# A change to a kernel

A Trainium2 kernel in Tile for eight cores. Each change is traced through the code before it is run; then its result is given, and at the end why.

## The inputs

From the reference program:

~~~python
kernel_name = 'mk_early_fusion_d1_tok_img2048_r4_7557e0'
~~~

The reference program's inputs, by name, type and shape, before any split over the cores:

~~~text
x: bfloat16 [64, 64, 64, 2]
txt: bfloat16 [64, 77, 512]
L0_tok_A: bfloat16 [64, 64, 64, 2]
L0_tok_B: bfloat16 [64, 64, 2]
L0_tok_log_dt: bfloat16 [64, 1]
L0_attn_w_qkv: bfloat16 [768, 512]
L0_attn_b_qkv: bfloat16 [768]
L0_attn_w_out: bfloat16 [512, 512]
L0_attn_b_out: bfloat16 [512]
L0_ffn_weight: bfloat16 [512, 512]
L0_ffn_bias: bfloat16 [512]
~~~

## The kernel

This version passes the check below. Parts that the changes do not touch are left out, as marked.

~~~python
from concourse import mybir
from concourse.masks import make_identity
from concourse.kernels.custom_comms.mesh import tile_mesh_alltoall_device
F32 = mybir.dt.float32
BF16 = mybir.dt.bfloat16
ALU = mybir.AluOpType
ACTF = mybir.ActivationFunctionType
AX = mybir.AxisListType
NC = 8
HL = 8
NB = 8
D = 512
ST = 64
SX = 77
S = ST + SX
NTXT = NB * SX
TXT_TILES = [(0, 128), (128, 128), (256, 128), (384, 128), (512, 104)]
GROUPS = [list(range(NC))]
def input_shard_spec():
    c = ("core_a", "core_b", "hbm")
    return {
        "x": (None, c, None, None),
        "txt": (c, None, None),
# ... lines 24 to 27 left out
def kernel(tc, ins, outs):
    nc = tc.nc
    out = outs[0][:, :, :]
    ins = {k: v[tuple([slice(None)] * len(v.shape))] for k, v in ins.items()}
    V, A, G, PE, SY = nc.vector, nc.scalar, nc.gpsimd, nc.tensor, nc.sync
    from contextlib import ExitStack
    with ExitStack() as ctx:
        ctx.enter_context(nc.allow_non_contiguous_dma(reason="small strided loads"))
        ctx.enter_context(nc.allow_low_precision(reason="bf16 operands of fp32 accumulations"))
        cst = ctx.enter_context(tc.sbuf_pool(name="cst", bufs=1))
        wk = ctx.enter_context(tc.sbuf_pool(name="wk", bufs=2))
        big = ctx.enter_context(tc.sbuf_pool(name="big", bufs=1))
        mm = ctx.enter_context(tc.psum_pool(name="mm", bufs=2))
        sh = ctx.enter_context(tc.sbuf_pool(name="sh", bufs=1))
        early = ExitStack()
        tk = early.enter_context(tc.sbuf_pool(name="tk", bufs=1))
        warm = cst.tile([128, 1], F32, name="warm")
        V.memset(warm[:], 0.0)
        A.activation(warm[:], warm[:], ACTF.Exp)
        ldt = cst.tile([128, HL], BF16, name="ldt")
        SY.dma_start(out=ldt[:], in_=ins["L0_tok_log_dt"].rearrange("h o -> o h").broadcast_to([128, HL]))
        Araw = tk.tile([128, HL, ST, 2], BF16, name="Araw")
        a_src = ins["L0_tok_A"].rearrange("h i j c -> i h j c")
        SY.dma_start(out=Araw[0:64], in_=a_src)
        SY.dma_start(out=Araw[64:128], in_=a_src)
        Braw = tk.tile([HL, ST, 2], BF16, name="Braw")
        SY.dma_start(out=Braw[:], in_=ins["L0_tok_B"])
        Craw = tk.tile([64, HL, ST, 2], BF16, name="Craw")
        A.dma_start(out=Craw[:], in_=ins["x"])
        txt = []
        tflat = ins["txt"].rearrange("b t d -> (b t) d")
        for k, (o, n) in enumerate(TXT_TILES):
            t = big.tile([128, D], BF16, name=f"txt{k}")
            SY.dma_start(out=t[:n], in_=tflat[o:o + n])
            txt.append(t)
        wq = sh.tile([128, 6, D], BF16, name="wq", offset=0)
        A.dma_start(out=wq[:], in_=ins["L0_attn_w_qkv"].rearrange("(m p) d -> p m d", p=128))
        wf = sh.tile([128, 4, D], BF16, name="wf", offset=6144)
        SY.dma_start(out=wf[:], in_=ins["L0_ffn_weight"].rearrange("(m p) d -> p m d", p=128))
        wo = sh.tile([128, 4, D], BF16, name="wo", offset=10240)
        SY.dma_start(out=wo[:], in_=ins["L0_attn_w_out"].rearrange("(m p) d -> p m d", p=128))
        bq = cst.tile([128, 6], BF16, name="bq")
        bsrc = ins["L0_attn_b_qkv"]
        for j in range(4):
            for pr in range(2):
                SY.dma_start(out=bq[32 * j:32 * j + 32, pr:4:2],
                             in_=bsrc[0:512].rearrange("(h j p r) -> j p r h", h=2, j=4, p=2)[j, pr])
        SY.dma_start(out=bq[:, 4:6], in_=bsrc[512:768].rearrange("(m p) -> p m", p=128))
        bvx = cst.tile([128, 2, 2], BF16, name="bvx")
        for j in range(4):
            for par in range(2):
                r0 = 32 * j + 16 * par
                SY.dma_start(out=bvx[r0:r0 + 16, :, 0], in_=bsrc[640:768].rearrange("(h j d) -> j d h", h=2, d=16)[j])
        brow = cst.tile([1, 2, D], BF16, name="brow")
        SY.dma_start(out=brow[:, 0, :], in_=ins["L0_attn_b_out"].unsqueeze(0))
        SY.dma_start(out=brow[:, 1, :], in_=ins["L0_ffn_bias"].unsqueeze(0))
        idb = cst.tile([128, 128], BF16, name="idb")
        make_identity(nc, idb[:])
# ... lines 86 to 89 left out
        ones1 = cst.tile([1, 128], BF16, name="ones1")
        V.memset(ones1[:], 1.0)
        with tc.psum_pool(name="tokp", bufs=1) as tp:
            dt = cst.tile([128, HL], F32, name="dt")
            A.activation(dt[:], ldt[:], ACTF.Exp)
            sgf = cst.tile([128, HL], F32, name="sgf")
            V.tensor_scalar(sgf[:], dt[:], 0.5, None, op0=ALU.mult)
# ... lines 97 to 100 left out
            for k, e in ((0, V), (1, G)):
                e.tensor_tensor(sI[k][:], idb[:].unsqueeze(1).to_broadcast([128, HL, 128]),
                                shl[:, k, :].unsqueeze(2).to_broadcast([128, HL, 128]), op=ALU.mult)
            Ab = tk.tile([128, HL, 128], BF16, name="Ab")
            V.tensor_copy(Ab[0:64, :, 0:64], Araw[0:64, :, :, 0])
            A.mul(Ab[0:64, :, 64:128], Araw[0:64, :, :, 1], -1.0)
            V.tensor_copy(Ab[64:128, :, 0:64], Araw[64:128, :, :, 1])
            A.copy(Ab[64:128, :, 64:128], Araw[64:128, :, :, 0])
# ... lines 109 to 112 left out
            def mmq(ps, pairs, start):
                n = len(pairs)
                for q in range(4):
                    for j, (l, r) in enumerate(pairs):
                        PE.matmul(ps[:, q, :], l(q), r(q), start=(start and q == 0 and j == 0),
                                  stop=(j == n - 1), skip_group_check=True)
# ... lines 119 to 122 left out
            for k in range(2):
                scaled(k, 0)
                gateA = A.copy(GTb[:, 4 * k:4 * k + 4, :], WTp[k][:])
                gate = V.tensor_copy(Gb[:, 4 * k:4 * k + 4, :], Wp[k][:])
            Bre = tk.tile([HL, 2, ST], BF16, name="Bre")
            V.tensor_copy(Bre[:], Braw[:].rearrange("h n c -> h c n"))
            bps = mm.tile([128, HL], BF16, name="bps", tag="mm")
            PE.transpose(bps[:], Bre[:].rearrange("h c n -> h (c n)"), idb[:HL, :HL])
            Bv = tk.tile([128, HL], BF16, name="Bv")
            V.tensor_copy(Bv[:], bps[:])
            Cre = tk.tile([64, HL, 2, ST], BF16, name="Cre")
            G.tensor_copy(Cre[:, :, 0, :], Craw[:, :, :, 0])
            G.tensor_scalar(Cre[:, :, 1, :], Craw[:, :, :, 1], -1.0, None, op0=ALU.mult)
            CT = tk.tile([128, HL, NC, 4, NB], BF16, name="CT")
            cps = mm.tile([128, HL, 64], BF16, name="cps", tag="mm")
            for h in range(HL):
                PE.transpose(cps[:, h, :], Cre[:, h, :, :].rearrange("p c n -> p (c n)"), idb[:64, :64])
            A.copy(CT[:, :, :, 0, :].rearrange("p h r c -> p (h r) c"),
                   cps[:].rearrange("p h (r c) -> p (h r) c", c=NB))
            def square(src, srcT, nm):
                Hb = tk.tile([128, HL, 128], BF16, name=f"{nm}b")
                HTb = tk.tile([128, HL, 128], BF16, name=f"{nm}Tb")
                for k in range(2):
                    h0 = 4 * k
                    p1 = tp.tile([128, 4, 128], F32, name="hp", tag="th", bufs=2)
                    mmq(p1, [(lambda q: srcT[:, h0 + q, :], lambda q: src[:, h0 + q, :])], True)
                    V.tensor_copy(Hb[:, h0:h0 + 4, :], p1[:])
                    p2 = tp.tile([128, 4, 128], F32, name="hp", tag="th", bufs=2)
                    mmq(p2, [(lambda q: src[:, h0 + q, :], lambda q: srcT[:, h0 + q, :])], True)
                    A.copy(HTb[:, h0:h0 + 4, :], p2[:])
                return Hb, HTb
            def times(Fb, FTb, Hb, HTb):
                for k in range(2):
                    h0 = 4 * k
                    mmq(Wp[k], [(lambda q: FTb[:, h0 + q, :], lambda q: Hb[:, h0 + q, :]),
                                (lambda q: idb[:], lambda q: Hb[:, h0 + q, :])], False)
                    mmq(WTp[k], [(lambda q: Fb[:, h0 + q, :], lambda q: HTb[:, h0 + q, :]),
                                 (lambda q: idb[:], lambda q: HTb[:, h0 + q, :])], False)
            H1, H1T = square(Gb, GTb, "H1")
            for k in range(2):
                scaled(k, 1)
            times(Gb, GTb, H1, H1T)
            H2, H2T = square(H1, H1T, "H2")
            Fb = tk.tile([128, HL, 128], BF16, name="Fb")
            FTb = tk.tile([128, HL, 128], BF16, name="FTb")
            for k in range(2):
                V.tensor_copy(Fb[:, 4 * k:4 * k + 4, :], Wp[k][:])
                A.copy(FTb[:, 4 * k:4 * k + 4, :], WTp[k][:])
            times(Fb, FTb, H2, H2T)
            Xb = tk.tile([128, HL, 128], BF16, name="Xb")
            kS = tk.tile([128, NC, 4, NB, HL], BF16, name="kS")
            def kblock(i):
                kp = tp.tile([128, HL, NC, NB], F32, name="kp", tag="th", bufs=2)
                for h in range(HL):
                    PE.matmul(kp[:, h], Xb[:, h, :], CT[:, h, :, i, :], start=h == 0, stop=True, skip_group_check=True)
                if i == 3:
                    V.tensor_copy(kS[:, 0:4, i].rearrange("p r c h -> p h r c"), kp[:, :, 0:4])
                    A.copy(kS[:, 4:8, i].rearrange("p r c h -> p h r c"), kp[:, :, 4:8])
                else:
                    (A.copy)(kS[:, :, i].rearrange("p r c h -> p h r c"), kp[:])
            for j in range(8):
                Wb = tk.tile([128, HL, 128], BF16, name="Wb", tag="Wb", bufs=2)
                WTs = tk.tile([128, HL, 128], BF16, name="WTs", tag="WTs", bufs=2)
                for k in range(2):
                    h0 = 4 * k
                    V.tensor_copy(Wb[:, h0:h0 + 4, :], Wp[k][:])
                    if j < 7:
                        A.mul(WTs[:, h0:h0 + 4, :], WTp[k][:], float(2 ** j))
                        mmq(Wp[k], [(lambda q: WTs[:, h0 + q, :], lambda q: Wb[:, h0 + q, :])], False)
                        if j < 6:
                            mmq(WTp[k], [(lambda q: Wb[:, h0 + q, :], lambda q: WTs[:, h0 + q, :])], False)
                if j == 0:
                    xp = tp.tile([128, HL], F32, name="xp0", tag="th", bufs=2)
                    for h in range(HL):
                        PE.matmul(xp[:, h:h + 1], WTs[:, h, :], Bv[:, h:h + 1], start=h == 0, stop=True, skip_group_check=True)
                    x0 = tk.tile([128, HL], F32, name="x0")
                    V.tensor_tensor(x0[:], xp[:], Bv[:], op=ALU.add)
                    V.tensor_tensor(Xb[:, :, 0], x0[:], dt[:], op=ALU.mult)
                if j < 7:
                    L = 2 ** j
                    xp = tp.tile([128, HL, L], F32, name="xp", tag="th", bufs=2)
                    for h in range(HL):
                        PE.matmul(xp[:, h, :], WTs[:, h, :], Xb[:, h, 0:L], start=h == 0, stop=True, skip_group_check=True)
                    V.scalar_tensor_tensor(Xb[:, :, L:2 * L], xp[:], 2.0, Xb[:, :, 0:L], op0=ALU.mult, op1=ALU.add)
                else:
                    kblock(0)
                    for i in range(3):
                        for k in range(2):
                            xp = tp.tile([128, 4, NC, NB], F32, name="cp", tag="th", bufs=2)
                            for q in range(4):
                                PE.matmul(xp[:, q], Wb[:, 4 * k + q, :], CT[:, 4 * k + q, :, i, :], start=q == 0, stop=True, skip_group_check=True)
                            V.scalar_tensor_tensor(CT[:, 4 * k:4 * k + 4, :, i + 1, :], xp[:], 256.0,
                                                   CT[:, 4 * k:4 * k + 4, :, i, :], op0=ALU.mult, op1=ALU.add)
                        kblock(i + 1)
        recv = tk.tile([128, NC, 4, NB, HL], BF16, name="recv")
        tile_mesh_alltoall_device(tc, recv[:].rearrange("p r i c h -> p r (i c h)"),
                                  kS[:].rearrange("p r i c h -> p r (i c h)"), replica_groups=GROUPS)
# ... lines 220 to 226 stand in the diff
            V.bn_aggr(mv[:n], st[:n])
            ve = wk.tile([128, 1], F32, name="ve", tag="ve", bufs=4)
            V.tensor_scalar(ve[:n], mv[:n, 1:2], 1e-5, None, op0=ALU.add)
            rs = wk.tile([128, 1], F32, name="rs", tag="rs", bufs=4)
# ... lines 231 to 239 stand in the diff
            ps = layernorm_T(txt[k][:n], n, V, mm.tile([128, 4, 128], BF16, name="lnps", tag="mm"))
            A.copy(xTx[:, :, o:o + n], ps[:, :, :n])
        wqT = big.tile([128, 4, 768], BF16, name="wqT")
        woT = big.tile([128, 4, D], BF16, name="woT")
        wfT = big.tile([128, 4, D], BF16, name="wfT")
        flips = [0]
        def wtrans(src, dst, nm):
            for m in range(nm):
                ps = mm.tile([128, 4, 128], BF16, name="wps", tag="mm")
                for kc in range(4):
                    PE.transpose(ps[:, kc, :], src[:, m, kc * 128:(kc + 1) * 128], idb[:])
                cp = A.copy
                if nm == 6 and m < 4:
                    for gg in range(2):
                        g = 2 * m + gg
                        d4 = dst[:, :, 0:512].rearrange("p k (h q j r) -> p k h q j r", h=2, q=2, j=4)[:, :, g // 4, :, g % 4]
                        cp(d4, ps[:, :, gg * 64:gg * 64 + 64].rearrange("p k (q r) -> p k q r", q=2))
                else:
                    cp(dst[:, :, m * 128:(m + 1) * 128], ps[:])
                flips[0] ^= 1
        wtrans(wq, wqT, 6)
        bqf = cst.tile([128, 6], F32, name="bqf")
        V.tensor_copy(bqf[:], bq[:])
        Sk = cst.tile([128, 8, 2, 16], BF16, name="Sk")
        G.tensor_copy(Sk[:], idb[:].rearrange("p (g d) -> p g d", d=16).unsqueeze(2).to_broadcast([128, 8, 2, 16]))
        pmask = cst.tile([128, 2], F32, name="pmask")
        V.tensor_reduce(pmask[:], id32[:].rearrange("p (j r d) -> p r j d", r=2, d=16), axis=AX.XY, op=ALU.add)
        rmask = cst.tile([128, 4, 2], F32, name="rmask")
        V.tensor_reduce(rmask[:], id32[:].rearrange("p (q r t) -> p q r t", r=2, t=16)[:, :, :, 0:13], axis=AX.X, op=ALU.add)
        rmb = cst.tile([128, 4, 2], BF16, name="rmb")
        V.tensor_copy(rmb[:], rmask[:])
        qT = big.tile([128, 4, NB, S], BF16, name="qT")
        kb_t = sh.tile([128, NB * ST], BF16, name="kb_t", offset=34912)
        kb_x = sh.tile([128, NTXT], BF16, name="kb_x", offset=33664)
        kzt = big.tile([128, 2, NB, 2, ST], BF16, name="kzt")
        kzx = big.tile([128, 2, NB, 2, 64], BF16, name="kzx")
        kzr = big.tile([128, 2, NB, 2, 16], BF16, name="kzr")
        G.memset(kzr[:], 0.0)
        Vt = big.tile([128, NB, 8, 2, 16], BF16, name="Vt")
        Vx = big.tile([128, NB, 8, 2, 16], BF16, name="Vx")
        Vr = big.tile([128, NB, 8, 2, 16], BF16, name="Vr")
# ... lines 281 to 310 stand in the diff
        def any_bank(nm, half):
            banks[0] += 1
# ... lines 313 to 319 stand in the diff
            for b in range(4):
                for kc in range(4):
                    for r in range(2):
                        PE.matmul(ps[64 * r:64 * r + 64, b].rearrange("p g d -> p (g d)"), lhs(kc, b0 + b), wqT[:, kc, 640:768],
                                  start=kc == 0 and b == 0, stop=kc == 3, skip_group_check=True)
            for par in range(2):
# ... lines 326 to 334 stand in the diff
        G.memset(xTr[:], 0.0)
        for r in range(2):
            G.tensor_copy(xTr[:, :, :, r, 0:13], xTx[:, :, 0:NTXT].rearrange("p k (b t) -> p k b t", t=SX)[:, :, :, 64:77])
        for s in range(2):
            ps = mm.tile([128, 8, 16], F32, name="vrp", tag="mm")
            for bqi in range(4):
                b = 4 * s + bqi
                for kc in range(4):
                    PE.matmul(ps[32 * bqi:32 * bqi + 32].rearrange("p g d -> p (g d)"),
                              xTr[:, kc, b].rearrange("p r t -> p (r t)"),
                              wqT[:, kc, 640:768], start=kc == 0, stop=kc == 3)
            vrs = wk.tile([128, 8, 16], BF16, name="vrs", tag="vrs", bufs=2)
            A.copy(vrs[:], ps[:])
            for par in range(2):
                G.tensor_tensor(Vr[:, 4 * s:4 * s + 4, :, par, :], vrs[:].unsqueeze(1).to_broadcast([128, 4, 8, 16]),
                                rmb[:, :, par].unsqueeze(2).unsqueeze(3).to_broadcast([128, 4, 8, 16]), op=ALU.mult)
        wsum = cst.tile([128, 1], F32, name="wsum")
        V.tensor_reduce(wsum[:], wf[:].rearrange("p m d -> p (m d)"), axis=AX.X, op=ALU.add, apply_absolute_value=True)
        ones32 = cst.tile([128, 128], F32, name="ones32")
        V.memset(ones32[:], 1.0)
        sps = mm.tile([128, 1], F32, name="sps", tag="mm")
        PE.matmul(sps[:], ones32[:], wsum[:], start=True, stop=True)
        scale = cst.tile([128, 1], F32, name="scale")
        V.tensor_scalar(scale[:], sps[:], 1.0 / (D * D), None, op0=ALU.mult)
        thr = cst.tile([128, 2], F32, name="thr")
        V.tensor_scalar(thr[:, 0:1], scale[:], 1e-10, 0.5, op0=ALU.add, op1=ALU.mult)
        V.tensor_scalar(thr[:, 1:2], scale[:], 1e-10, -0.5, op0=ALU.add, op1=ALU.mult)
        wneg = sh.tile([128, 4, D], BF16, name="wneg", offset=14336)
        V.tensor_scalar(wneg[:], wf[:], thr[:, 1:2], None, op0=ALU.is_lt)
        wt = sh.tile([128, 4, D], BF16, name="wt", offset=18432)
        V.tensor_scalar(wt[:], wf[:], thr[:, 0:1], None, op0=ALU.is_gt)
        for m in range(4):
            G.tensor_tensor(wt[:, m], wt[:, m], wneg[:, m], op=ALU.subtract)
        wop = sh.tile([128, 4, 2, 2, 4, 32], BF16, name="wop", offset=22528)
        for pr in range(2):
            G.tensor_copy(wop[:, :, :, pr].rearrange("p m h j r -> p (m h) j r"),
                          wo[:].rearrange("p m (h j q r) -> p (m h) q j r", h=2, j=4, q=2)[:, :, pr])
        wopv = wop[:].rearrange("p m h q j r -> p m (h q j r)")
        wtrans(wopv, woT, 4)
        wtrans(wt, wfT, 4)
        bop = mm.tile([1, D], F32, name="bop", tag="mm")
        for c in range(4):
            PE.matmul(bop[:], bvx[:, c // 2, 0:1], woT[:, c, :], start=c == 0, stop=c == 3)
        borow = cst.tile([1, D], BF16, name="borow")
        V.tensor_tensor(borow[:], bop[:], brow[:, 0, :], op=ALU.add)
        DS = cst.tile([128, 2, 128], BF16, name="DS")
        DSr = cst.tile([128, 4, 128], BF16, name="DSr")
        G.memset(DS[:], 0.0)
        G.memset(DSr[:], 0.0)
        for bb in range(2):
            for par in range(2):
                for rep in range(2):
                    o = bb * 16 + rep * 8 + par
                    G.memset(DS[par * 64:par * 64 + 64, bb, o:o + 103:34], 1.0)
                    for q in (bb, bb + 2):
                        G.tensor_copy(DSr[:, q, o:o + 103:34], rmask[:, q, par:par + 1].to_broadcast([128, 4]))
        Bsel = cst.tile([128, 4, 2, 8, 16], BF16, name="Bsel")
        for bb in range(2):
            G.tensor_copy(Bsel[:, :, bb], idb[:].rearrange("p (c b e m) -> p c b e m", b=2, e=2, m=8)[:, :, bb, 0].unsqueeze(3).to_broadcast([128, 4, 8, 16]))
        gated.close()
        pp = ctx.enter_context(tc.psum_pool(name="pp", bufs=1, reuse_waits="tile"))
        xTt = sh.tile([128, 4, NB * ST], BF16, name="xTt", offset=35936)
# ... lines 397 to 426 stand in the diff
                PE.matmul(o, kz[r, c // 2, b].rearrange("p r t -> p (r t)"), qT[r, c, b, :], start=i == 0, stop=True, skip_group_check=True)
            return f
        def rem_region(s, c):
            def f(j, o, i):
                r = slice(32 * j, 32 * j + 32)
                for bqi in range(4):
                    b = 4 * s + bqi
                    PE.matmul(o[32 * bqi:32 * bqi + 32], kzr[r, c // 2, b].rearrange("p r t -> p (r t)"), qT[r, c, b, :],
                              start=i == 0, stop=True, skip_group_check=True)
            return f
        sends = []
        def post(t, m, is_tok):
            if is_tok:
                n = 128
                cols = lambda c: aT[:, c, 2 * m:2 * m + 2].rearrange("p b s -> p (b s)")
# ... lines 442 to 539 stand in the diff
~~~

## The check

Each version is built for the chip and then run in the instruction-level simulator with its race detector on. The run must end, and the outputs must be finite and agree with the reference within bounds. A version can fail by a data race, a semaphore race, a deadlock, NaN or inf, wrong values, a read of memory that it has not written, or a refusal by the build. The simulator fills memory that was never written with NaN and refuses most reads of bytes that still belong to an earlier tile. Tile gives a tile its slot at its first write; tiles of one tag take their slots in the order in which the code first writes them, while other ready work may be reordered; a deadlock over slots is found when the kernel is built.

## Change 1, to the kernel above

~~~diff
--- before.py
+++ after.py
@@ -220,7 +220,7 @@
         gated = ExitStack()
         gated.enter_context(tc.issue_after(gate.ins))
         gated.enter_context(tc.issue_after(gateA.ins))
-        def layernorm_T(src, n, eng, ps, dst_tag="xn"):
+        def normalise(src, n, eng):
             st = wk.tile([128, 6], F32, name="st", tag="st", bufs=4)
             V.bn_stats(st[:n], src)
             mv = wk.tile([128, 2], F32, name="mv", tag="mv", bufs=4)
@@ -231,9 +231,13 @@
             G.tensor_tensor(rs[:n], ve[:n], nhalf[:n], op=ALU.pow)
             xn = wk.tile([128, D], BF16, name="xn", tag="xn", bufs=3)
             eng.tensor_scalar(xn[:n], src, mv[:n, 0:1], rs[:n], op0=ALU.subtract, op1=ALU.mult)
+            return xn
+        def transposed(xn, n, ps):
             for kc in range(4):
                 PE.transpose(ps[:, kc, :n], xn[:n, kc * 128:(kc + 1) * 128], idb[:n, :n])
             return ps
+        def layernorm_T(src, n, eng, ps):
+            return transposed(normalise(src, n, eng), n, ps)
         xTx = sh.tile([128, 4, NTXT + 8], BF16, name="xTx", offset=26624)
         G.memset(xTx[:, :, NTXT:], 0.0)
         for k, (o, n) in enumerate(TXT_TILES):
@@ -281,30 +285,37 @@
         G.memset(Vt[:], 0.0)
         G.memset(Vx[:], 0.0)
         def qkv(xT, segs, q_out, kb, kz_out, bank, qeng):
-            for (o, n, b0, nbt) in segs:
-                for c in range(4):
-                    ps = bank("qps")
-                    for kc in range(4):
-                        PE.matmul(ps[:, :n], wqT[:, kc, c * 128:(c + 1) * 128], xT(kc, o, n), start=kc == 0, stop=kc == 3)
-                    t = n // nbt
-                    if qeng[c] == "A":
-                        A.activation(q_out(c, b0, nbt), ps[:, :n].rearrange("p (b t) -> p b t", t=t), ACTF.Identity, bias=bqf[:, c:c + 1])
-                    else:
-                        V.tensor_scalar(q_out(c, b0, nbt), ps[:, :n].rearrange("p (b t) -> p b t", t=t), bqf[:, c:c + 1], None, op0=ALU.add)
+            def q_unit(o, n, b0, nbt, c):
+                ps = bank("qps")
+                for kc in range(4):
+                    PE.matmul(ps[:, :n], wqT[:, kc, c * 128:(c + 1) * 128], xT(kc, o, n), start=kc == 0, stop=kc == 3)
+                src = ps[:, :n].rearrange("p (b t) -> p b t", t=n // nbt)
+                if qeng[c] == "A":
+                    A.activation(q_out(c, b0, nbt), src, ACTF.Identity, bias=bqf[:, c:c + 1])
+                else:
+                    V.tensor_scalar(q_out(c, b0, nbt), src, bqf[:, c:c + 1], None, op0=ALU.add)
+            def k_unit(o, n, b0, nbt):
                 ps = bank("kps")
                 for kc in range(4):
                     PE.matmul(ps[:, :n], wqT[:, kc, 512:640], xT(kc, o, n), start=kc == 0, stop=kc == 3)
                 V.tensor_scalar(kb[:, o:o + n], ps[:, :n], bqf[:, 4:5], None, op0=ALU.add)
-                for c in range(2):
-                    ps = bank("kxp")
-                    PE.matmul(ps[:, :n], Sk[:, 4 * c:4 * c + 4].rearrange("p g r d -> p (g r d)"), kb[:, o:o + n], start=True, stop=True)
-                    t = n // nbt
-                    pv = ps[:, :n].rearrange("p (b t) -> p b t", t=t)
-                    A.activation(kz_out(c, b0, nbt, 0), pv[:, :, 0:64], ACTF.Copy, scale=pmask[:, 0:1])
-                    V.tensor_scalar(kz_out(c, b0, nbt, 1), pv[:, :, 0:64], pmask[:, 1:2], None, op0=ALU.mult)
-                    if t > 64:
-                        for par in range(2):
-                            V.tensor_scalar(kzr[:, c, b0:b0 + nbt, par, 0:13], pv[:, :, 64:77], pmask[:, par:par + 1], None, op0=ALU.mult)
+            def z_unit(o, n, b0, nbt, c):
+                ps = bank("kxp")
+                PE.matmul(ps[:, :n], Sk[:, 4 * c:4 * c + 4].rearrange("p g r d -> p (g r d)"), kb[:, o:o + n], start=True, stop=True)
+                t = n // nbt
+                pv = ps[:, :n].rearrange("p (b t) -> p b t", t=t)
+                A.activation(kz_out(c, b0, nbt, 0), pv[:, :, 0:64], ACTF.Copy, scale=pmask[:, 0:1])
+                V.tensor_scalar(kz_out(c, b0, nbt, 1), pv[:, :, 0:64], pmask[:, 1:2], None, op0=ALU.mult)
+                if t > 64:
+                    for par in range(2):
+                        V.tensor_scalar(kzr[:, c, b0:b0 + nbt, par, 0:13], pv[:, :, 64:77], pmask[:, par:par + 1], None, op0=ALU.mult)
+            units = []
+            for g in segs:
+                units.append(lambda g=g: k_unit(*g))
+                units += [lambda g=g, c=c: q_unit(*g, c) for c in range(2)]
+                units += [lambda g=g, c=c: z_unit(*g, c) for c in range(2)]
+                units += [lambda g=g, c=c: q_unit(*g, c) for c in range(2, 4)]
+            return units
         def mm_bank(nm):
             return mm.tile([128, 512], F32, name=nm, tag="mm")
         banks = [0]
@@ -313,7 +324,7 @@
             if banks[0] % 2 == 0:
                 return mm_bank(nm)
             if half == 0:
-                return pp.tile([128, 512], F32, name=nm, tag="sc", bufs=3)
+                return pp.tile([128, 512], F32, name=nm, tag="sc", bufs=4)
             return pp.tile([128, 512], F32, name=nm, tag="av", bufs=2)
         def vproj(lhs, Vout, b0):
             ps = mm.tile([128, 4, 8, 16], F32, name="vps", tag="mm")
@@ -326,9 +337,10 @@
                 r = slice(par * 64, par * 64 + 64)
                 (A.copy if par else V.tensor_copy)(Vout[r, b0:b0 + 4, :, par, :].rearrange("p b g d -> p (b g) d"),
                                                    ps[r].rearrange("p b g d -> p (b g) d"))
-        qkv(lambda kc, o, n: xTx[:, kc, o:o + n], [(0, 308, 0, 4), (308, 308, 4, 4)],
+        for u in qkv(lambda kc, o, n: xTx[:, kc, o:o + n], [(0, 308, 0, 4), (308, 308, 4, 4)],
             lambda c, b0, n: qT[:, c, b0:b0 + n, ST:S], kb_x,
-            lambda c, b0, n, par: kzx[:, c, b0:b0 + n, par, :], mm_bank, "AAAA")
+            lambda c, b0, n, par: kzx[:, c, b0:b0 + n, par, :], mm_bank, "AAAA"):
+            u()
         for b0 in (0, 4):
             vproj(lambda kc, b: xTx[:, kc, b * SX:b * SX + 64], Vx, b0)
         xTr = sh.tile([128, 4, NB, 2, 16], BF16, name="xTr", offset=31616)
@@ -397,30 +409,29 @@
         rec2 = big.tile([128, 4, NB, NC, HL], BF16, name="rec2")
         for c in range(NB):
             (V.tensor_copy, G.tensor_copy, V.tensor_copy, A.copy)[c % 4](rec2[:, :, c], recv[:, :, :, c, :].rearrange("p r i h -> p i r h"))
-        def tok_half(half):
-            for m in (2 * half, 2 * half + 1):
-                ps = pp.tile([128, 4, 128], BF16, name="rps", tag="ln", bufs=1)
-                for i in range(4):
-                    PE.transpose(ps[:, i, :], rec2[:, i, 2 * m:2 * m + 2].rearrange("p c r h -> p (c r h)"), idb[:])
-                ps2 = layernorm_T(ps[:].rearrange("p i l -> p (i l)"), 128, V, pp.tile([128, 4, 128], BF16, name="lnps", tag="av", bufs=2))
-                (V.tensor_copy if m % 2 else A.copy)(xTt[:, :, m * 128:(m + 1) * 128], ps2[:])
-            qkv(lambda kc, o, n: xTt[:, kc, o:o + n], [(256 * half, 256, 4 * half, 4)],
-                lambda c, b0, n: qT[:, c, b0:b0 + n, 0:ST], kb_t,
-                lambda c, b0, n, par: kzt[:, c, b0:b0 + n, par, :], lambda nm: any_bank(nm, half), "AVAV" if half == 0 else "VVVV")
-            vproj(lambda kc, b: xTt[:, kc, b * ST:b * ST + 64], Vt, 4 * half)
+        for m in range(4):
+            ps = pp.tile([128, 4, 128], BF16, name="rps", tag="sc", bufs=4)
+            for i in range(4):
+                PE.transpose(ps[:, i, :], rec2[:, i, 2 * m:2 * m + 2].rearrange("p c r h -> p (c r h)"), idb[:])
+            ps2 = layernorm_T(ps[:].rearrange("p i l -> p (i l)"), 128, V, pp.tile([128, 4, 128], BF16, name="lnps", tag="av", bufs=2))
+            (V.tensor_copy if m % 2 else A.copy)(xTt[:, :, m * 128:(m + 1) * 128], ps2[:])
+        def tok_qkv(half):
+            units = qkv(lambda kc, o, n: xTt[:, kc, o:o + n], [(256 * half, 256, 4 * half, 4)],
+                        lambda c, b0, n: qT[:, c, b0:b0 + n, 0:ST], kb_t,
+                        lambda c, b0, n, par: kzt[:, c, b0:b0 + n, par, :], lambda nm: any_bank(nm, half), "VAVA" if half == 0 else "VVVV")
+            units.append(lambda: vproj(lambda kc, b: xTt[:, kc, b * ST:b * ST + 64], Vt, 4 * half))
+            return units
         early.close()
         at = ctx.enter_context(tc.sbuf_pool(name="at", bufs=1, reuse_waits="tile"))
         aT = big.tile([128, 4, NB, ST], BF16, name="aT")
         exr = at.tile([128, 2, 4, 4, S], BF16, name="exr")
         every = [sh.tile([128, NC, D], BF16, name=f"ev{t}", offset=8192 * (t % 5)) for t in range(9)]
-        def scores(regions, jj, dsts):
+        def scores(regions, j, dst):
             n = len(regions)
-            sc = [pp.tile([128, 512], F32, name="sc", tag="sc", bufs=3) for _ in dsts]
+            sc = pp.tile([128, 512], F32, name="sc", tag="sc", bufs=4)
             for i, f in enumerate(regions):
-                for k in range(len(dsts)):
-                    f(jj + k, sc[k][:, i * S:(i + 1) * S], i)
-            for k, dst in enumerate(dsts):
-                A.activation(dst, sc[k][:, 0:n * S].rearrange("p (n s) -> p n s", s=S), ACTF.Exp, scale=0.25)
+                f(j, sc[:, i * S:(i + 1) * S], i)
+            A.activation(dst, sc[:, 0:n * S].rearrange("p (n s) -> p n s", s=S), ACTF.Exp, scale=0.25)
         def main_region(kz, b, c):
             def f(j, o, i):
                 r = slice(32 * j, 32 * j + 32)
@@ -442,98 +453,137 @@
             else:
                 o, n = TXT_TILES[m]
                 cols = lambda c: aTx[:, c, o:o + n]
-            ps = mm.tile([128, D], F32, name="ops", tag="mm")
-            PE.matmul(ps[:n], ones1[:, :n], borow[:], start=True, stop=False, skip_group_check=True)
-            if is_tok:
-                for i in range(4):
-                    PE.matmul(ps[:, i * 128:(i + 1) * 128], rec2[:, i, 2 * m:2 * m + 2].rearrange("p c r h -> p (c r h)"), idb[:],
-                              start=False, stop=False, skip_group_check=True)
-            else:
-                PE.matmul(ps[:n], idb[:n, :n], txt[m][:n], start=False, stop=False, skip_group_check=True)
-            for c in range(4):
-                PE.matmul(ps[:n], cols(c), woT[:, c, :], start=False, stop=c == 3, skip_group_check=True)
-            ps2 = layernorm_T(ps[:n], n, V, pp.tile([128, 4, 128], BF16, name="lnps", tag="ln", bufs=1))
-            yT = wk.tile([128, 4, 128], BF16, name="yT", tag="yT", bufs=3)
-            V.tensor_scalar(yT[:, :, :n], ps2[:, :, :n], scale[:], None, op0=ALU.mult)
-            PE.matmul(ps[:n], ones1[:, :n], brow[:, 1, :], start=False, stop=False, skip_group_check=True)
-            for c in range(4):
-                PE.matmul(ps[:n], yT[:, c, :n], wfT[:, c, :], start=False, stop=c == 3, skip_group_check=True)
-            o_t = wk.tile([128, D], BF16, name="o_t", tag="o_t", bufs=5)
-            A.copy(o_t[:n], ps[:n])
-            ev = every[t]
-            with tc.collective(replica_groups=GROUPS, shared_outs=[ev[:]], sems=1) as cc:
-                (rs,) = cc.sems
-                inc = cc.remote_dma_broadcast_einops(ev[:n], o_t[:n], remote_sem=rs, repeat="R p f -> S p R f")
-                cc.wait_inc(rs, inc, acquire=[ev[:]])
-            if is_tok:
-                for c2 in range(2):
-                    dst = out.rearrange("(r b) s d -> b s r d", r=NC)[2 * m + c2, 0:ST]
-                    SY.dma_start(out=dst, in_=ev[64 * c2:64 * c2 + 64])
-            else:
-                f = o
-                while f < o + n:
-                    b = f // SX
-                    e = min(o + n, (b + 1) * SX)
-                    dst = out.rearrange("(r b) s d -> b s r d", r=NC)[b, ST + f - b * SX:ST + e - b * SX]
-                    SY.dma_start(out=dst, in_=ev[f - o:e - o])
-                    f = e
+            st = {}
+            def proj_a():
+                ps = st["ps"] = mm.tile([128, D], F32, name="ops", tag="mm")
+                PE.matmul(ps[:n], ones1[:, :n], borow[:], start=True, stop=False, skip_group_check=True)
+                if is_tok:
+                    for i in range(4):
+                        PE.matmul(ps[:, i * 128:(i + 1) * 128], rec2[:, i, 2 * m:2 * m + 2].rearrange("p c r h -> p (c r h)"), idb[:],
+                                  start=False, stop=False, skip_group_check=True)
+                else:
+                    PE.matmul(ps[:n], idb[:n, :n], txt[m][:n], start=False, stop=False, skip_group_check=True)
+            def proj_b(cs):
+                ps = st["ps"]
+                for c in cs:
+                    PE.matmul(ps[:n], cols(c), woT[:, c, :], start=False, stop=c == 3, skip_group_check=True)
+                if cs[-1] == 3:
+                    st["xn"] = normalise(ps[:n], n, V)
+            def turn():
+                ps2 = transposed(st["xn"], n, pp.tile([128, 4, 128], BF16, name="lnps", tag="av", bufs=2))
+                yT = st["yT"] = wk.tile([128, 4, 128], BF16, name="yT", tag="yT", bufs=3)
+                V.tensor_scalar(yT[:, :, :n], ps2[:, :, :n], scale[:], None, op0=ALU.mult)
+            def ffn(cs):
+                ps, yT = st["ps"], st["yT"]
+                if cs[0] == 0:
+                    PE.matmul(ps[:n], ones1[:, :n], brow[:, 1, :], start=False, stop=False, skip_group_check=True)
+                for c in cs:
+                    PE.matmul(ps[:n], yT[:, c, :n], wfT[:, c, :], start=False, stop=c == 3, skip_group_check=True)
+                if cs[-1] == 3:
+                    send()
+            def send():
+                o_t = wk.tile([128, D], BF16, name="o_t", tag="o_t", bufs=5)
+                V.tensor_copy(o_t[:n], st["ps"][:n])
+                ev = every[t]
+                with tc.collective(replica_groups=GROUPS, shared_outs=[ev[:]], sems=1) as cc:
+                    (rs,) = cc.sems
+                    inc = cc.remote_dma_broadcast_einops(ev[:n], o_t[:n], remote_sem=rs, repeat="R p f -> S p R f")
+                    cc.wait_inc(rs, inc, acquire=[ev[:]])
+                if is_tok:
+                    for c2 in range(2):
+                        dst = out.rearrange("(r b) s d -> b s r d", r=NC)[2 * m + c2, 0:ST]
+                        SY.dma_start(out=dst, in_=ev[64 * c2:64 * c2 + 64])
+                else:
+                    f = o
+                    while f < o + n:
+                        b = f // SX
+                        e = min(o + n, (b + 1) * SX)
+                        dst = out.rearrange("(r b) s d -> b s r d", r=NC)[b, ST + f - b * SX:ST + e - b * SX]
+                        SY.dma_start(out=dst, in_=ev[f - o:e - o])
+                        f = e
+            return ([proj_a, lambda: proj_b((0, 1)), lambda: proj_b((2, 3))], [turn], [lambda: ffn((0, 1)), lambda: ffn((2, 3))])
         aTx = big.tile([128, 4, NTXT], BF16, name="aTx")
         plan = [[(True, 0), (False, 0)], [(True, 1), (False, 1)], [(True, 2), (False, 2)], [(True, 3), (False, 3), (False, 4)]]
         exd = {}
         def pair_scores(bp):
-            if bp % 2 == 0:
-                s = bp // 2
-                for jj in (0, 2):
-                    for c0 in (0, 2):
-                        scores([rem_region(s, c) for c in (c0, c0 + 1)], jj, [exr[:, s, c0:c0 + 2, j, :] for j in (jj, jj + 1)])
+            units = []
             for b in (2 * bp, 2 * bp + 1):
                 ex = exd[b] = at.tile([128, 8, 4, S], BF16, name="ex", tag="ex", bufs=4)
                 regs = [main_region(kz, b, c) for kz in (kzx, kzt) for c in range(4)]
                 for i0 in (0, 3, 6):
                     i1 = min(8, i0 + 3)
-                    for jj in (0, 2):
-                        scores(regs[i0:i1], jj, [ex[:, i0:i1, j, :] for j in (jj, jj + 1)])
+                    units += [lambda r=regs[i0:i1], j=j, d=ex[:, i0:i1, j, :]: scores(r, j, d) for j in range(4)]
+                if b % 4 == 0:
+                    s = b // 4
+                    units += [lambda c0=c0, j=j: scores([rem_region(s, c) for c in (c0, c0 + 1)], j, exr[:, s, c0:c0 + 2, j, :])
+                              for c0 in (0, 2) for j in range(4)]
+            return units
         def pair_out(bp):
             bs = (2 * bp, 2 * bp + 1)
-            den = pp.tile([128, S], F32, name="den", tag="av", bufs=2)
+            st = {}
             terms = []
             for bb, b in enumerate(bs):
                 for j in range(4):
                     terms += [(DS[:, bb, 32 * j:32 * j + 32], lambda c, b=b, j=j, tl=tl: exd[b][:, tl * 4 + c, j, :]) for tl in range(2)]
                     terms.append((DSr[:, b % 4, 32 * j:32 * j + 32], lambda c, b=b, j=j: exr[:, b // 4, c, j, :]))
-            for k, (w, x) in enumerate(terms):
-                for c in range(4):
-                    PE.matmul(den[32 * c:32 * c + 32], w, x(c), start=k == 0, stop=k == len(terms) - 1, skip_group_check=True)
-            rcp = wk.tile([128, S], BF16, name="rcp", tag="rcp", bufs=2)
-            V.reciprocal(rcp[:], den[:])
-            for bb, b in enumerate(bs):
-                s = b // 4
-                for cp in range(2):
-                    num = pp.tile([128, 2, S], F32, name="num", tag="av", bufs=2)
-                    for c2 in range(2):
-                        c = 2 * cp + c2
-                        for tl, Vb in enumerate((Vx, Vt, Vr)):
-                            for j in range(4):
-                                x = exr[:, s, c, j, :] if tl == 2 else exd[b][:, tl * 4 + c, j, :]
-                                PE.matmul(num[32 * j:32 * j + 32, c2, :], Vb[:, b, 4 * (c // 2) + j].rearrange("p r d -> p (r d)"), x,
-                                          start=tl == 0, stop=tl == 2, skip_group_check=True)
-                    nb_ = wk.tile([128, 2, S], BF16, name="nb_", tag="nb_", bufs=4)
-                    (V.tensor_copy if cp else A.copy)(nb_[:], num[:])
-                    rb = pp.tile([128, 2, S], F32, name="rb", tag="av", bufs=2)
-                    for c2 in range(2):
-                        c = 2 * cp + c2
-                        PE.matmul(rb[:, c2, :], Bsel[:, c, bb].rearrange("p m d -> p (m d)"), rcp[:],
-                                  start=True, stop=True, skip_group_check=True)
-                    V.tensor_tensor(aT[:, 2 * cp:2 * cp + 2, b, :], rb[:, :, 0:ST], nb_[:, :, 0:ST], op=ALU.mult)
-                    V.tensor_tensor(aTx[:, 2 * cp:2 * cp + 2, b * SX:(b + 1) * SX], rb[:, :, ST:S], nb_[:, :, ST:S], op=ALU.mult)
-        tok_half(0)
-        pair_scores(0)
-        tok_half(1)
-        slot = 0
-        for bp in range(4):
-            if bp < 3:
-                pair_scores(bp + 1)
-            pair_out(bp)
-            for (is_tok, m) in plan[bp]:
-                post(slot, m, is_tok)
-                slot += 1
+            def den(k0, k1):
+                if k0 == 0:
+                    st["den"] = pp.tile([128, S], F32, name="den", tag="av", bufs=2)
+                d = st["den"]
+                for k in range(k0, k1):
+                    w, x = terms[k]
+                    for c in range(4):
+                        PE.matmul(d[32 * c:32 * c + 32], w, x(c), start=k == 0, stop=k == len(terms) - 1, skip_group_check=True)
+                if k1 == len(terms):
+                    rcp = st["rcp"] = wk.tile([128, S], BF16, name="rcp", tag="rcp", bufs=2)
+                    V.reciprocal(rcp[:], d[:])
+            def num(b, cp):
+                num = pp.tile([128, 2, S], F32, name="num", tag="av", bufs=2)
+                for c2 in range(2):
+                    c = 2 * cp + c2
+                    for tl, Vb in enumerate((Vx, Vt, Vr)):
+                        for j in range(4):
+                            x = exr[:, b // 4, c, j, :] if tl == 2 else exd[b][:, tl * 4 + c, j, :]
+                            PE.matmul(num[32 * j:32 * j + 32, c2, :], Vb[:, b, 4 * (c // 2) + j].rearrange("p r d -> p (r d)"), x,
+                                      start=tl == 0, stop=tl == 2, skip_group_check=True)
+                nb_ = st[b, cp] = wk.tile([128, 2, S], BF16, name="nb_", tag="nb_", bufs=4)
+                V.tensor_copy(nb_[:], num[:])
+            def norm(b, cp):
+                rb = pp.tile([128, 2, S], F32, name="rb", tag="av", bufs=2)
+                for c2 in range(2):
+                    PE.matmul(rb[:, c2, :], Bsel[:, 2 * cp + c2, b % 2].rearrange("p m d -> p (m d)"), st["rcp"][:],
+                              start=True, stop=True, skip_group_check=True)
+                nb_ = st[b, cp]
+                V.tensor_tensor(aT[:, 2 * cp:2 * cp + 2, b, :], rb[:, :, 0:ST], nb_[:, :, 0:ST], op=ALU.mult)
+                V.tensor_tensor(aTx[:, 2 * cp:2 * cp + 2, b * SX:(b + 1) * SX], rb[:, :, ST:S], nb_[:, :, ST:S], op=ALU.mult)
+            units = [lambda k=k: den(k, k + 4) for k in range(0, 24, 4)]
+            todo = [(b, cp) for b in bs for cp in range(2)]
+            units += [lambda: num(*todo[0])]
+            for i in range(4):
+                if i < 3:
+                    units.append(lambda i=i: num(*todo[i + 1]))
+                units.append(lambda i=i: norm(*todo[i]))
+            return units
+        def merge(a, b):
+            na, nb = len(a), len(b)
+            seq = sorted([((i + 0.5) / na, 0, i) for i in range(na)] + [((i + 0.5) / nb, 1, i) for i in range(nb)])
+            return [(a, b)[w][i] for _, w, i in seq]
+        def run(units):
+            for u in units:
+                u()
+        with tc.manual_schedule(engines={mybir.EngineType.PE}):
+            run(tok_qkv(0))
+            run(merge(pair_scores(0), tok_qkv(1)))
+            late = []
+            slot = 0
+            for bp in range(4):
+                posts = []
+                for (is_tok, m) in plan[bp]:
+                    posts.append(post(slot, m, is_tok))
+                    slot += 1
+                firsts = [u for p3 in posts for u in p3[0]]
+                seq = merge(pair_out(bp), late)
+                late = [u for p3 in posts for u in p3[1]] + [u for p3 in posts for u in p3[2]]
+                seq += firsts
+                run(merge(pair_scores(bp + 1), seq) if bp < 3 else seq)
+            run(late)
~~~

### Trace

1. The hunks, in order.
   - `layernorm_T` is split into `normalise` (statistics and `xn`, tag "xn", bufs 3) and `transposed` (PE into a given PSUM tile).
   - `qkv` now returns a list of closures: K, Q0, Q1, Z0, Z1, Q2, Q3.
   - `any_bank`: tag "sc" goes from bufs 3 to bufs 4.
   - The text call runs its units at once.
   - `tok_half` becomes a loop over m, with `rps` moved from tag "ln" to "sc", plus `tok_qkv(half)` as units.
   - `scores` handles one j and one "sc" tile.
   - `post` is split into firsts (`proj_a`, two `proj_b`), `turn` and two `ffn`; its `lnps` moves from "ln" to "av".
   - `pair_scores` and `pair_out` return units.
   - New `merge` and `run`, and a new driver inside `with tc.manual_schedule(engines={mybir.EngineType.PE}):`.

2. Split of the layernorm. `normalise` ends in `return xn`, and `transposed(xn, n, ps)` reads `xn[:n, ...]` and `idb[:n, :n]`, as before. For the two one-call users the composition writes the same bytes. `dst_tag` is gone and no printed caller passes it. Closes by `return transposed(normalise(src, n, eng), n, ps)`.

3. PSUM banks after the prologue. `mm` has 2 banks. `pp` has "sc" with 4 and "av" with 2, and every printed "ln" use is replaced. The total is 2 + 4 + 2 = 8 banks, the whole of PSUM. The old sum was 2 + 3 + 2 + 1 = 8, so space holds.

4. Is each `qkv` value still made before it is read? For half 0 the order is K, Q0, Q1, Z0, Z1, Q2, Q3, then `vproj`. Z reads `kb[:, o:o + n]`, written by the `V.tensor_scalar` of `k_unit`, which comes first. The lambdas bind `g=g` and `c=c`. The text `kzr` is written in Z when `t = 308 // 4 = 77 > 64`. Tokens have t = 64 and skip it. No late-binding fault.

5. Does `scores` read a finished `qT`? `pair_scores(0)` covers b = 0 and 1, plus the remainder for s = 0, which reads `qT[r, c, b, :]` for b = 0..3. `run(tok_qkv(0))` precedes it and writes b = 0..3. The s = 1 remainder is in `pair_scores(2)` (b = 4), long after `tok_qkv(1)`. `ex` has 4 slots: b = 4 takes the slot of b = 0 in `pair_scores(2)`, which is run at bp = 1, after all of `pair_out(0)`. The order is consistent.

6. Tag "av" in `pair_out`. `den` stays open over 6 units of 4 terms (24 terms = 2 batches × 4 j × 3). Meanwhile a `turn` may take the other slot; its reader, `V.tensor_scalar(yT...)`, needs no later PE work. `num` for item 0 follows the last `den` unit. After it come num 1, norm 0, num 2, norm 1, num 3, norm 2, norm 3. Each `num` is released by `V.tensor_copy(nb_[:], num[:])` and each `rb` by two VectorE multiplies, so no "av" slot depends on a later PE instruction. At bp = 0, `late` is empty. `merge` never divides by the empty length, since `range(0)` yields nothing.

7. Accumulation flags in the long-lived `ps`. `proj_a` starts the bank with `start=True`. VectorE reads it in `normalise`, and `ffn` adds with `start=False`. The Trainium skill's PSUM page says a synchronised read of a partial sum inside a group is allowed and that VectorE does not change the written bits. No other matmul has its start flag in that bank while the tile is live, because live tiles hold separate banks. Values survive the split.

8. Now the lifetime of `ps` against its 2 slots. `mm.tile([128, D], F32, name="ops", tag="mm")` takes the pool's `bufs=2`. Its first write is the `ones1` matmul of `proj_a`, and its last read is `V.tensor_copy(o_t[:n], st["ps"][:n])` in `send()`. That is called only by `ffn((2, 3))`, which belongs to the third list. How many such tiles are open at once?
   - bp = 0: `firsts` opens posts 0 and 1. Both slots are taken.
   - bp = 1: `seq = merge(pair_out(1), late)` contains the ffn of posts 0 and 1; `seq += firsts` puts the projections of 2 and 3 behind them. At most two are open.
   - bp = 2: likewise for 4 and 5.
   - bp = 3: the merged `late` closes 4 and 5. Then `plan[3]` is `[(True, 3), (False, 3), (False, 4)]`, three posts.

9. The last trip in PE order. `firsts = [u for p3 in posts for u in p3[0]]` lists proj_a(6), proj_b(6) twice, proj_a(7), proj_b(7) twice, proj_a(8), proj_b(8) twice. `run(seq)` emits all nine units, and only afterwards does `run(late)` emit the turns and ffns of 6, 7 and 8. proj_a(6) takes one "mm" slot and proj_a(7) the other. proj_a(8) needs post 6's slot, the older one, or any freed one. Post 6's slot is freed only after its ffn matmuls on PE and the VectorE copy; post 7's likewise.

10. Could the scheduler move ffn(6) in front of proj_a(8)? Outside a manual block other ready work may be reordered, and the old code wrote each post's ffn before the next post. Here PE is named in `tc.manual_schedule(engines={mybir.EngineType.PE})`, which by its wording keeps PE in the written order. So proj_a(8) stands in front of ffn(6) and ffn(7) on PE and waits for what only one of these can bring. The Trainium skill's TensorE page gives MATMULs program order, with only LDWEIGHTS pulled ahead, so the queue does not undo this either.

11. Remaining places. "xn" has 3 slots, and posts 6 to 8 hold exactly three, freed by the turns. `yT` has 3 slots for three turns. `o_t` has 5. All are legal, but the "mm" count of three open tiles on two slots is not met by any of them.

12. Weighing. Data order, flags and bank count hold. The one fault found is the cycle at bp = 3: the first matmul of post 8 waits for an "mm" slot, the slot waits for `send()` of post 6 or 7, and that waits for ffn matmuls placed later on PE. With PE order fixed it occurs on every schedule, and the build should find it as a slot deadlock. The remaining doubt is whether the manual block really pins PE to the written order. Forecast: a deadlock.

Verdict before the run: it deadlocks (chance of passing: 6 in 100).

### Result

The version deadlocked.

~~~text
concourse.bass_interp.DeadlockException: Deadlock detected!
Tile ops_3208 (needed by I-3209, InstMatmult from kernel.py::459) is waiting for a slot of tag 'mm' of pool 'mm' (bufs=2); all of that tag's slots are held by ops_3171, ops_3191.
If the tiles on a line above must be live at the same time, raise bufs= for their tag or give some of them another tag.
Core 0, ins I-3210, InstMatmult from kernel.py::465 deadlocked waiting for instruction I-3209, InstMatmult from kernel.py::459 to start in instruction I-3210
Core 0, ins I-3211, InstMatmult from kernel.py::469 deadlocked waiting for instruction I-3210, InstMatmult from kernel.py::465 to start in instruction I-3211
Core 0, ins I-3212, InstMatmult from kernel.py::469 deadlocked waiting for instruction I-3211, InstMatmult from kernel.py::469 to start in instruction I-3212
Core 0, ins I-3213, InstMatmult from kernel.py::469 deadlocked waiting for instruction I-3212, InstMatmult from kernel.py::469 to start in instruction I-3213
Core 0, ins I-3216, InstBNStats from kernel.py::225 deadlocked waiting for instruction I-3214, InstMatmult from kernel.py::469 to complete in instruction I-3216
Core 0, ins I-3218, InstBNStatsAggregate from kernel.py::227 deadlocked waiting for instruction I-3216, InstBNStats from kernel.py::225 to complete in instruction I-3218
Core 0, ins I-3220, InstTensorScalarPtr from kernel.py::229 deadlocked waiting for instruction I-3218, InstBNStatsAggregate from kernel.py::227 to complete in instruction I-3220
Core 0, ins I-3222, InstTensorTensor from kernel.py::231 deadlocked waiting for instruction I-3220, InstTensorScalarPtr from kernel.py::229 to complete in instruction I-3222
Core 0, ins I-3224, InstTensorScalarPtr from kernel.py::233 deadlocked waitin
~~~

## Trying a fix

Steps 8, 9 and 12 found this: ops_3208 is post 8's tile, I-3209 its `ones1` matmul, and ops_3171 and ops_3191 are posts 6 and 7. The message is cut. Post 8 needs a third bank; the idle "sc" banks supply it without disturbing the written PE order.

~~~diff
--- before.py
+++ after.py
@@ -456,5 +456,5 @@
             st = {}
             def proj_a():
-                ps = st["ps"] = mm.tile([128, D], F32, name="ops", tag="mm")
+                ps = st["ps"] = pp.tile([128, D], F32, name="ops", tag="sc", bufs=4) if t == 8 else mm.tile([128, D], F32, name="ops", tag="mm")
                 PE.matmul(ps[:n], ones1[:, :n], borow[:], start=True, stop=False, skip_group_check=True)
                 if is_tok:
~~~

`pair_scores(3)` runs at bp = 2, so every "sc" tile is released by its Exp before post 8 opens, and no score follows. Posts 6 and 7 keep the two "mm" slots. The tile is one bank and PSUM stays at eight. Three `xn` and three `yT` fit their counts. The remaining risk is a race or wrong value that the deadlock hid, notably around the sends. Chance of passing: 84 in 100.

The patched version passed the check.

The pass confirms that a third bank breaks the cycle; the patched version was not run on a chip. The patch cures the fault and keeps the written order, at the price of a hard-coded `t == 8`. Writing post 6's turn and ffn before post 8's projection is another place to mend. "every "sc" tile is released by its Exp" is false: `rps` and the half 0 tiles of `any_bank` have other readers.

## Why change 1 failed

The rule: a slot is held until the tile's last use, and the PE instructions inside `tc.manual_schedule(engines={mybir.EngineType.PE})` keep their written order. The first half comes from the tile rules, the second from the block's wording, which the deadlock bears out. Before the change each post wrote its ffn and `A.copy(o_t[:n], ps[:n])` ahead of the next post's tile, and no manual block fixed the order.

On a chip. The build stops while the instructions are being ordered, so no program exists and nothing reaches a chip.

The trace in hindsight. Steps 8 and 9 decided the case, with step 10 supplying the fixed order on PE. Step 10 rested on reading the name `tc.manual_schedule` as pinning PE to the written order. The deadlock bears that out: with free reordering, the turn and ffn units of the two earlier posts need nothing from the third and could have run first. The patched version does not test this reading, since it changes the number of banks available and leaves the order alone. The recounts hold: 24 `den` terms in 6 units, 2 + 4 + 2 = 8 banks, three `xn` slots for three posts.

To carry over. When a change splits a tile's producer and its releasing reader into separately ordered units on an engine whose order is fixed by hand, count the tiles open at once at each point of the written order against that tag's `bufs`; here the longest plan entry is the point that exceeds it.
